# A change to a kernel

A Trainium2 kernel in raw Bass. Each change is traced through the code before it is run; then its result is given, and at the end why.

## The inputs

From the reference program:

~~~python
kernel_name = 'mk_vit_tower_d2_tok_img1024_r4_d8ce14'
~~~

The reference program's inputs, by name, type and shape:

~~~text
x: float32 [16, 3, 96, 96]
L0_tok_W_lin: float32 [256, 768]
L0_tok_b_lin: float32 [256]
L0_tok_class_token: float32 [1, 1, 256]
L0_tok_position_embeddings: float32 [1, 37, 256]
L0_attn_w_q: float32 [256, 1024]
L0_attn_w_k: float32 [256, 1024]
L0_attn_w_v: float32 [256, 1024]
L0_attn_w_o: float32 [1024, 256]
L0_attn_rel_bias_table: float32 [32, 16]
L0_ffn_router_w: float32 [7, 256]
L0_ffn_w_gate: float32 [7, 256, 1024]
L0_ffn_w_up: float32 [7, 256, 1024]
L0_ffn_w_down: float32 [7, 1024, 256]
L0_ffn_sw_gate: float32 [1, 256, 1024]
L0_ffn_sw_up: float32 [1, 256, 1024]
L0_ffn_sw_down: float32 [1, 1024, 256]
L1_attn_W_delta: float32 [256, 256]
L1_attn_b_delta: float32 [256]
L1_attn_W_value: float32 [256, 256]
L1_attn_b_value: float32 [256]
L1_ffn_W_r: float32 [256, 256]
L1_ffn_W_k: float32 [256, 256]
L1_ffn_W_v: float32 [256, 256]
L1_ffn_mu_r: float32 [256]
L1_ffn_mu_k: float32 [256]
~~~

## The kernel

This version passes the check below. Parts that the changes do not touch are left out, as marked.

~~~python
import math
from contextlib import ExitStack
import numpy as np
import concourse.bass as bass
from concourse import mybir
F32 = mybir.dt.float32
F32R = mybir.dt.float32r
ACT = mybir.ActivationFunctionType
ALU = mybir.AluOpType
AX = mybir.AxisListType
P = 128
B = 16
PATCH = 16
GRID = 96 // PATCH
NP = GRID * GRID
T = NP + 1
N = B * T
D = 256
KD = D // P
# ... lines 20 to 23 left out
INNER = HEADS * DH
HP = INNER // P
HID = 1024
KH = HID // P
E = 7
NX = E + 1
C = 2
NC = N // C
BC = B // C
NPC = BC * NP
PAIRS = B // 2
PPC = PAIRS // C
NT = 640
# ... lines 37 to 41 left out
VR = T2 + T
SC = 8 * T2
SLOTS = 256
ST = SLOTS // P
W1 = KD * HID
BUCKETS = 32
EPS = 1e-5
MC = [(0, 0), (1, 0), (0, 1), (1, 1)]
# ... lines 50 to 60 left out
FRONT = 12
BACK = KH * C - FRONT
YROWS = E * SLOTS
def pat(a, off, *dims):
    return bass.AP(a.tensor, a.offset + off, [list(a.ap[0])] + [list(d) for d in dims])
def vit_tower(nc, patches, w_lin, par, const, table, w_q, w_k, w_v, w_o, w_gate, w_up, w_down, w_l1, out):
    ctx = ExitStack()
    with ctx:
# ... lines 69 to 72 left out
        ws = sb("w_stage", 3 * W1)
        vreg = sb("v_region", PAIRS * INNER)
        hT = sb("hT", KD * N)
        xnf = sb("xn_f32", KD * NT)
# ... lines 77 to 92 left out
        wh = sb("w_hi", 3 * W1, F32R)
        wl = sb("w_lo", 3 * W1, F32R)
        cr = sb("c_region", 2 * HP * N, F32R)
        xh = sb("xn_hi", KD * NT, F32R)
        xl = sb("xn_lo", KD * NT, F32R)
# ... lines 98 to 101 left out
        patch_s = vreg[:, 0:PW]
        wlin_s = vreg[:, PW:PW + KF * D]
        patch_h, patch_l = cr[:, 0:PW], cr[:, PW:2 * PW]
        v_all = vreg[:, :]
        def v_half(pair, n):
            return v_all[0:VR, pair * INNER + n * 512:pair * INNER + (n + 1) * 512]
# ... lines 108 to 114 stand in the diff
        def xg(e):
            o = 2 * KH * SLOTS + (e % 2) * 2 * G
            return cr[:, o:o + G], cr[:, o + G:o + 2 * G]
        r0 += 4 * G
        bh_h, bh_l = cr[:, r0:r0 + BACK * NC], cr[:, r0 + BACK * NC:r0 + 2 * BACK * NC]
        r0 += 2 * BACK * NC
        assert r0 <= 2 * HP * N
        silu_g, prod_g = sreg[:, 0:2 * G], sreg[:, 2 * G:4 * G]
        L1W = 5 * KD * D
# ... lines 124 to 130 stand in the diff
        place, slot_w = stat[:, 0:TT], stat[:, 8:8 + ST]
        yw_h, yw_l = xg(E)
        def hot(st, c, n0=0, n1=NC):
            return (xh, xl)[st][:, c * NT + n0:c * NT + n1]
# ... lines 135 to 137 left out
        r1 = L1W + 4 * KD * N
        assert rx + (E + 2) * G + TT * D <= r1 and E * N <= rx + E * G
        rcb = cb[:, CB_R:CB]
# ... lines 141 to 151 stand in the diff
        route = sreg[:, 4 * G + 2 * NC:3072]
        ex, sel = route[:, 0:35], route[:, 265:305]
        bias_q = ptb[:, 0:HEADS * T]
# ... lines 155 to 163 left out
        s = {n: sem(n) for n in (
            "d_par d_const d_table d_l1 d_out "
            "const_set pad_set gap_set bias_mm bias_ev d_bias tok_hi tok_lo tok_mm cls_set h_ready "
            "ln_mean ln_xc ln_sq ln_var ln_log ln_rs ln_xn ln_hi ln_lo "
            "v_mm v_ev_act v_ev_dve q_mm k_mm q_ev k_ev sc_mm sc_ev maxed shifted expd summed recip normed "
            "pt_mm pt_ev ctx_mm ctx_hi ctx_lo wo_mm "
            "d_zero d_rows d_x1 d_x2 xt_mm xt_ok sel_set pos_mm count_set rows_set acc_ok acc1_ok "
            "g_mm g_silu g_mul g_hi g_lo xg_mm g_xh g_xl g_y y_ok r_scaled mixed spread_mm hot_ok slot_ok yw_hi yw_lo merged "
# ... lines 172 to 179 stand in the diff
        w_lo = [sem(f"w_lo{i}") for i in range(3)]
        HALVES = ("g0", "u0", "g1", "u1")
        PARTS = HALVES + ("dn",)
        d_e = {n: sem(f"d_{n}") for n in PARTS}
        hi_e = {n: sem(f"hi_{n}") for n in PARTS}
        lo_e = {n: sem(f"lo_{n}") for n in PARTS}
        d_y = [sem(f"d_y{i}") for i in range(2)]
        d_back = [sem(f"d_back{t}") for t in range(TT)]
        def bank(k, cols=512, off=0):
            return ps[:, k, off:off + cols]
        def chunk(a, c, width=N):
            return pat(a, c * NC, [width, KD], [1, NC])
# ... lines 192 to 221 left out
        def _(sp):
            for i in range(3):
                for o, x, n in ((wlin_s, w_lin, KF * D // 3), (patch_s, patches, PW // 3)):
                    sp.dma_start(o[:, i * n:(i + 1) * n], x[:, i * n:(i + 1) * n]).then_inc(d_patch[i], 16)
            sp.dma_start(pb[:], par).then_inc(s["d_par"], 16)
            sp.dma_start(cb[:], const).then_inc(s["d_const"], 16)
            sp.dma_start(tb[0:BUCKETS, :], table).then_inc(s["d_table"], 16)
# ... lines 229 to 232 left out
            sp.dma_start(part(2).rearrange("p (k n) -> p k n", k=KD), rows(w_v, KD)).then_inc(d_w[2], 16)
            sp.dma_start(part(1).rearrange("p (k n) -> p k n", k=KD), rows(w_k, KD)).then_inc(d_w[1], 16)
            sp.dma_start(part(0).rearrange("p (k n) -> p k n", k=KD), rows(w_q, KD)).then_inc(d_w[0], 16)
            sp.wait_ge(w_lo[2], 1)
            sp.wait_ge(s["up_lo"], 1)
            sp.dma_start(part(2).rearrange("p (k n) -> p k n", k=HP), rows(w_o, HP)).then_inc(d_w[2], 16)
            sp.wait_ge(s["bias_ev"], 2)
            sp.wait_ge(s["gap_set"], 1)
            for b2 in range(2):
                sp.dma_start(bias[b2 * RT:b2 * RT + T, :], bias_q[0:T, :]).then_inc(s["d_bias"], 16)
# ... lines 243 to 256 left out
            def reload(n, e, rows=KH):
                sp.wait_ge(lo_e[n], e)
                load(n, e, rows)
            sp.wait_ge(w_lo[0], 1)
            sp.wait_ge(s["up_lo"], 3)
            load("g0", 0)
            sp.wait_ge(w_lo[1], 1)
            sp.wait_ge(s["up_lo"], 2)
# ... lines 265 to 267 left out
            sp.wait_ge(w_lo[2], 2)
# ... lines 269 to 272 left out
            sp.wait_ge(s["d_rows"], 16 * 2 * TT)
            sp.dma_start(x_rows[:, 0:G].rearrange("p (s n) -> p s n", s=ST),
                         xrows[0:SLOTS, :].rearrange("(s p) n -> p s n", p=P)).then_inc(s["d_x1"], 16)
            sp.dma_start(x_rows[:, G:E * G].rearrange("p (s n) -> p s n", n=D),
# ... lines 277 to 280 left out
                reload("dn", e)
                for n in HALVES:
                    reload(n, e + 1)
# ... lines 284 to 292 stand in the diff
                             chunk(tmp[5], c)).then_inc(s["d_out"], 16)
            sp.wait_ge(s["d_out"], 16 * C)
        @block.gpsimd
        def _(pool):
# ... lines 297 to 300 left out
            for a in (xnf, xh, xl):
                g.memset(pat(a[:], N, [NT, KD], [1, NT - N]).bitcast(F32), 0.0).then_inc(s["pad_set"], 1)
            g.memset(bias[0:QR, :], 0.0).then_inc(s["gap_set"], 1)
            g.memset(sreg[0:QR, 0:3 * SC], 0.0).then_inc(s["gap_set"], 1)
            def half_low(n, e):
                pool.wait_ge(hi_e[n], e + 1)
                g.tensor_tensor(piece(wl, n), piece(ws, n), piece(wh, n).bitcast(F32),
                                ALU.subtract).then_inc(lo_e[n], 1)
            def down_low(e, rows=KH):
                pool.wait_ge(hi_e["dn"], e + 1)
                g.tensor_tensor(piece(wl, "dn", rows), piece(ws, "dn", rows), piece(wh, "dn", rows).bitcast(F32),
                                ALU.subtract).then_inc(lo_e["dn"], 1)
            for p in (2, 1, 0):
                r = slice(p * W1 + W1 // 2, (p + 1) * W1)
                pool.wait_ge(w_hi[p], 2 if p == 2 else 1)
                if p == 0:
                    pool.wait_ge(s["ln_lo"], 1)
                g.tensor_tensor(wl[:, r], ws[:, r], wh[:, r].bitcast(F32), ALU.subtract).then_inc(s["up_lo"], 1)
            for t in range(2 * HP + 1):
# ... lines 320 to 324 left out
                if t >= 1:
# ... lines 326 to 328 left out
                    g.tensor_tensor(sc, sc, pat(stat[0:QR, :], (u % 3) * 24 + 16, [1, 8], [0, T]),
                                    ALU.mult).then_inc(s["normed"], 1)
# ... lines 331 to 337 left out
            pool.wait_ge(hi_e["u1"], 1)
# ... lines 339 to 343 left out
            w.then_inc(lo_e["u1"], 1)
# ... lines 345 to 373 left out
            with pool.Else():
                def dense_expert(e):
# ... lines 376 to 381 left out
                    def low(u):
                        pool.wait_ge(s["hid_hi"], e * 16 + (u + 1 - BACK))
                        g.tensor_tensor(hid_l[:, (u % 4) * NC:(u % 4 + 1) * NC],
                                        wprod_b[:, (u % 2) * NC:(u % 2 + 1) * NC],
                                        hid_h[:, (u % 4) * NC:(u % 4 + 1) * NC].bitcast(F32),
                                        ALU.subtract).then_inc(s["hid_lo"], 1)
# ... lines 388 to 397 left out
                    g.tensor_copy(cbe, cbc[:, bass.ds((e - 1) * N, N)]).then_inc(s["cbe_set"], 1)
# ... lines 399 to 417 left out
                g.tensor_tensor(tmp[5][:, r], hT[:, r], tmp[2][:, r], ALU.add).then_inc(s["out0_ok"], 1)
        @block.scalar
        def _(act):
# ... lines 421 to 448 left out
            def high(L, c):
                act.wait_ge(s["ln_xn"], 2 * L + c + 1)
                a.activation(chunk(xh[:], c, NT), chunk(xnf[:], c, NT), ACT.Copy).then_inc(s["ln_hi"], 1)
# ... lines 452 to 510 left out
            def piece_high(n, e, rows=KH):
                act.wait_ge(d_e[n], e * 16 + 16)
                a.activation(piece(wh, n, rows), piece(ws, n, rows), ACT.Copy).then_inc(hi_e[n], 1)
            def shared_down_high(i, done):
                h = slice(2 * W1 + i * W1 // 2, 2 * W1 + (i + 1) * W1 // 2)
                act.wait_ge(d_e["dn"], 16)
                a.activation(wh[:, h], ws[:, h], ACT.Copy).then_inc(done, 1)
# ... lines 518 to 532 left out
            def shared_high(u):
                act.wait_ge(s["gate_mul"], u + 1)
                if u >= 4:
                    act.wait_ge(s["dn_mm"], u - 3)
                a.activation(hid_h[:, (u % 4) * NC:(u % 4 + 1) * NC], prod_b[:, (u % 2) * NC:(u % 2 + 1) * NC],
                             ACT.Copy).then_inc(s["hid_hi"], 1)
            def tokens_copy(i):
                n0, n1, b, o = XT[i]
                act.wait_ge(s["xt_mm"], i + 1)
                a.activation(xt_f[:, n0 * P:n1 * P], bank(b, (n1 - n0) * P, o), ACT.Copy).then_inc(s["xt_ok"], 1)
# ... lines 543 to 565 left out
            def rows_high(e):
                act.wait_ge(s["xg_mm"], e)
                src = bank(0) if e == 1 else pat(bank(4), SLOTS, [512, KD], [1, SLOTS])
                a.activation(xg(e)[0], src, ACT.Copy).then_inc(s["g_xh"], 1)
            rows_high(1)
            act.wait_ge(s["gu_mm"], FRONT)
            piece_high("g1", 1)
# ... lines 573 to 583 stand in the diff
                             ACT.Silu).then_inc(s["b_silu"], 1)
            def back_high(i):
                act.wait_ge(s["b_mul"], i + 1)
                a.activation(bh_h[:, i * NC:(i + 1) * NC], prod_k[:, (i % 2) * NC:(i % 2 + 1) * NC],
                             ACT.Copy).then_inc(s["b_hi"], 1)
            def scale_second(t):
                n = tokens(t)
                act.wait_ge(d_back[t], 32)
                a.activation(back1[0:n, t * D:(t + 1) * D], back1[0:n, t * D:(t + 1) * D], ACT.Copy,
# ... lines 593 to 600 left out
            def dense_expert(e):
                def high(u):
                    act.wait_ge(s["weighted"], e * 16 + (u - 13))
                    act.wait_ge(s["dn_mm"], e * 16 + (u - 3 - BACK))
                    a.activation(hid_h[:, (u % 4) * NC:(u % 4 + 1) * NC], wprod_b[:, (u % 2) * NC:(u % 2 + 1) * NC],
                                 ACT.Copy).then_inc(s["hid_hi"], 1)
# ... lines 607 to 612 left out
            with act.If(act.value_load(count_i[0:1, 0:1]) <= SLOTS):
                def gathered_expert(e):
# ... lines 615 to 619 left out
                    def high(i):
                        act.wait_ge(s["g_mul"], x * 4 + (i + 1))
                        a.activation(gh_h[:, i * G:(i + 1) * G], prod_g[:, (i % 2) * G:(i % 2 + 1) * G],
                                     ACT.Copy).then_inc(s["g_hi"], 1)
# ... lines 624 to 629 left out
                    high(1)
                    piece_high("u0", e + 1)
                    silu(2)
                    high(2)
                    silu(3)
                    if not final:
# ... lines 636 to 642 stand in the diff
                        piece_high("u1", e + 1)
                    if e == 1:
                        weight_exponentials()
                    act.wait_ge(s["g_y"], e)
                    if final:
                        act.wait_ge(s["slot_ok"], 2)
                        for st in range(ST):
                            a.activation(yw_h[:, st * D:(st + 1) * D], bank(4 + st, D), ACT.Copy,
                                         scale=slot_w[:, st:st + 1]).then_inc(s["yw_hi"], 1)
                        piece_high("dn", NX, KH // 2)
# ... lines 653 to 656 left out
                    a.activation(y_s[:, o:o + D], bank(4, D), ACT.Copy).then_inc(s["y_ok"], 1)
# ... lines 658 to 661 left out
                for e in range(1, NX):
                    gathered_expert(e)
                back_silu(0)
                back_silu(1)
# ... lines 666 to 677 stand in the diff
                    act.wait_ge(s["gate_mul"], e * 16 - BACK)
                    for n in HALVES:
                        piece_high(n, e)
                    act.wait_ge(s["dn_mm"], e * 16 - BACK)
# ... lines 682 to 684 left out
                with act.Fori(2, NX) as e:
                    all_high(e)
                    dense_expert(e)
                act.wait_ge(s["gate_mul"], NX * 16 - BACK)
                piece_high("g0", NX)
                piece_high("u0", NX)
# ... lines 691 to 711 stand in the diff
                    r = slice(m * N + c * NC, m * N + (c + 1) * NC)
                    act.wait_ge(s["ra_sig"], 4 * c + m + 1)
                    a.activation(tmp[2][:, r], tmp[0][:, r], ACT.Copy, scale=-1.0, bias=1.0).then_inc(s["ra_sig"], 1)
            def previous(c):
                act.wait_ge(s["ln_xn"], 8 + 2 * c)
                for m in range(KD):
# ... lines 718 to 734 stand in the diff
                    act.wait_ge(s["rk_mm"], 4 * c + 3 + m)
                    a.activation(tmp[0][:, m * N + c * NC:m * N + (c + 1) * NC], bank(4 + i, NC),
                                 ACT.Sigmoid).then_inc(s["r_sig"], 1)
            deltas(0)
            deltas(1)
# ... lines 740 to 760 stand in the diff
            v = nc.vector
            chain = [0]
            def link(ins):
# ... lines 764 to 766 left out
            def sub(o, x, hi):
                return v.tensor_tensor(o, x, hi.bitcast(F32), ALU.subtract)
            def w_low(p, n):
                return sub(wl[:, p * W1:p * W1 + n], ws[:, p * W1:p * W1 + n],
                           wh[:, p * W1:p * W1 + n]).then_inc(w_lo[p], 1)
            for k in range(KF):
                for j, (o, x, h, n) in enumerate(((wl, wlin_s, wh, D), (patch_l, patch_s, patch_h, B * NP))):
                    r = slice(k * n, (k + 1) * n)
                    dve.wait_ge(s["tok_hi"], 2 * k + j + 1)
                    sub(o[:, r], x[:, r], h[:, r]).then_inc(s["tok_lo"], 1)
# ... lines 777 to 779 left out
            v.tensor_copy(pat(hT[:], 0, [N, KD], [T, B]),
                          pat(small[:], 0, [1, KD], [0, B])).then_inc(s["cls_set"], 1)
# ... lines 782 to 792 left out
            def normal(L, c):
                dve.wait_ge(s["ln_rs"], 2 * L + c + 1)
                v.tensor_tensor(chunk(xnf[:], c, NT), chunk(xc[:], c), pat(rstd[:], c * NC, [0, KD], [1, NC]),
                                ALU.mult).then_inc(s["ln_xn"], 1)
            def low(L, c):
                dve.wait_ge(s["ln_hi"], 2 * L + c + 1)
                sub(chunk(xl[:], c, NT), chunk(xnf[:], c, NT), chunk(xh[:], c, NT)).then_inc(s["ln_lo"], 1)
# ... lines 800 to 888 left out
            def rank_experts(t0, t1):
                n = t1 - t0
                jj, ee = ([8, n], [0, E], [1, E]), ([8, n], [1, E], [0, E])
                three = ([49, n], [E, E], [1, E])
# ... lines 893 to 957 left out
            for u in range(FRONT):
                r = slice((u % 2) * NC, (u % 2 + 1) * NC)
                dve.wait_ge(s["silu_ok"], u + 1)
                if u >= 2:
                    dve.wait_ge(s["hid_hi"], u - 1)
                    dve.wait_ge(s["hid_lo"], u - 1)
                v.tensor_tensor(prod_b[:, r], silu_b[:, r], bank(2 * (u % 2) + 1, NC),
                                ALU.mult).then_inc(s["gate_mul"], 1)
# ... lines 966 to 989 left out
                if u == 10:
                    dve.wait_ge(s["dn_mm"], KH)
                    add_shared(0, s["acc_ok"])
                    add_shared(1, s["acc_ok"])
            def rows_low(e):
                x_h, x_l = xg(e)
                dve.wait_ge(s["g_xh"], e)
                src = bank(0) if e == 1 else pat(bank(4), SLOTS, [512, KD], [1, SLOTS])
                sub(pat(x_l, 0, [SLOTS, KD], [1, SLOTS]), pat(src, 0, [SLOTS, KD], [1, SLOTS]) if e == 1 else src,
                    pat(x_h, 0, [SLOTS, KD], [1, SLOTS])).then_inc(s["g_xl"], 1)
            rows_low(1)
            piece_low("g1", 1)
            def back_mul(i):
# ... lines 1003 to 1007 left out
                v.tensor_tensor(prod_k[:, r], silu_k[:, r], bank(2 * (i % 2) + 1, NC), ALU.mult).then_inc(s["b_mul"], 1)
# ... lines 1009 to 1012 left out
            def weigh(t):
# ... lines 1014 to 1016 left out
                v.scalar_tensor_tensor(out=back0[0:n, o:o + D], in0=back0[0:n, o:o + D],
                                       scalar=tok_w[0:n, t:t + 1], in1=back1[0:n, o:o + D],
                                       op0=ALU.mult, op1=ALU.add).then_inc(s["mixed"], 1)
            def back():
                back_mul(0)
                back_mul(1)
                for i in range(BACK):
# ... lines 1024 to 1032 stand in the diff
                    dve.wait_ge(s["weighted"], e * 16 + (u - 15))
                    r = slice((u % 2) * NC, (u % 2 + 1) * NC)
                    v.tensor_tensor(prod_b[:, r], silu_b[:, r], bank(2 * (u % 2) + 1, NC),
                                    ALU.mult).then_inc(s["gate_mul"], 1)
            link(v.tensor_scalar(small[:, 4:8], pb[:, PB_MUR:PB_MUR + 4], -1.0, 1.0, ALU.mult, ALU.add))
            linked = chain[0]
            with dve.If(dve.value_load(count_i[0:1, 0:1]) <= SLOTS):
# ... lines 1040 to 1055 left out
                def gathered_expert(e):
                    x, final = e - 1, e == E
                    def gate(i):
                        dve.wait_ge(s["g_silu"], x * 4 + (i + 1))
                        v.tensor_tensor(pat(prod_g, (i % 2) * G, [SLOTS, 2], [1, SLOTS]),
                                        pat(silu_g, (i % 2) * G, [SLOTS, 2], [1, SLOTS]),
                                        pat(bank(2 * (i % 2)), SLOTS, [512, 2], [1, SLOTS]),
                                        ALU.mult).then_inc(s["g_mul"], 1)
                    def low(i):
                        dve.wait_ge(s["g_hi"], x * 4 + (i + 1))
                        sub(gh_l[:, i * G:(i + 1) * G], prod_g[:, (i % 2) * G:(i % 2 + 1) * G],
                            gh_h[:, i * G:(i + 1) * G]).then_inc(s["g_lo"], 1)
# ... lines 1068 to 1079 left out
                    low(2)
# ... lines 1081 to 1085 left out
                    if final:
                        piece_low("u0", NX)
                    low(3)
                    if final:
# ... lines 1090 to 1096 stand in the diff
                    if final:
                        dve.wait_ge(s["slot_ok"], 2)
                        for st in range(ST):
                            dve.wait_ge(s["yw_hi"], st + 1)
                            r = slice(st * D, (st + 1) * D)
                            v.scalar_tensor_tensor(out=yw_l[:, r], in0=bank(4 + st, D), scalar=slot_w[:, st:st + 1],
                                                   in1=yw_h[:, r].bitcast(F32), op0=ALU.mult,
                                                   op1=ALU.subtract).then_inc(s["yw_lo"], 1)
                        weigh(2)
                        dve.wait_ge(hi_e["dn"], NX + 1)
                        sub(piece(wl, "dn", KH // 2), piece(ws, "dn", KH // 2),
                            piece(wh, "dn", KH // 2)).then_inc(lo_e["dn"], 1)
# ... lines 1109 to 1120 left out
                back_low(0)
                back_low(1)
                weigh(3)
# ... lines 1124 to 1138 stand in the diff
                add_merged(0, 1)
                add_merged(1, 1)
                normal(2, 0)
            with dve.Else():
# ... lines 1143 to 1146 left out
                dve.wait_ge(s["xg_mm"], 1)
# ... lines 1148 to 1156 left out
                with dve.Fori(2, NX) as e:
                    for n in ("g0", "g1"):
                        piece_low(n, e)
                    dve.wait_ge(hi_e["dn"], e + 1)
                    sub(piece(wl, "dn"), piece(ws, "dn"), piece(wh, "dn")).then_inc(lo_e["dn"], 1)
                    dense_expert(e)
                piece_low("g0", NX)
                dve.wait_ge(s["moe_mm"], KD)
# ... lines 1165 to 1187 stand in the diff
                dve.wait_ge(s["ra_sig"], 4 * c + 4)
                return v.memset(pat(tmp[2], c * NC, [N, KD], [T, BC]), 0.0)
            def states(c):
                for m in range(KD):
                    r = slice(m * N + c * NC, m * N + (c + 1) * NC)
                    w = v.tensor_tensor_scan(tmp[3][:, r], tmp[2][:, r], tmp[1][:, r], 0.0, ALU.mult, ALU.add)
                return w
            def add_states(c):
                for m in range(KD):
                    r = slice(m * N + c * NC, m * N + (c + 1) * NC)
                    v.tensor_tensor(hT[:, r], hT[:, r], tmp[3][:, r], ALU.add).then_inc(s["h_ready"], 1)
            def normal_spread(c):
                dve.wait_ge(s["ln_rs"], 7 + c)
                for m in range(KD):
                    v.tensor_tensor(pat(xnf[:], m * XW + c * BC * (T + 1) + 1, [T + 1, BC], [1, T]),
                                    pat(xc[:], m * N + c * NC, [T, BC], [1, T]),
                                    pat(rstd[:], c * NC, [T, BC], [1, T]), ALU.mult).then_inc(s["ln_xn"], 1)
            def mix(c, k):
                dve.wait_ge(s["ln_xn"], 8 + 2 * c)
                for m in range(KD):
                    j = 2 * k + m
                    dve.wait_ge(s["mix_mul"] if k else s["mixr_mul"], 2 * c + m + 1)
                    v.scalar_tensor_tensor(out=pat(tmp[2 + k], m * N + c * NC, [T, BC], [1, T]),
                                           in0=pat(xnf[:], m * XW + c * BC * (T + 1) + 1, [T + 1, BC], [1, T]),
# ... lines 1212 to 1233 stand in the diff
            normal_spread(0)
# ... lines 1235 to 1256 stand in the diff
                    link(w)
                    v.tensor_tensor(tmp[5][:, r], hT[:, r], tmp[2][:, r], ALU.add).then_inc(s["out_ok"], 1)
        @block.tensor
        def _(pe):
            mm = nc.tensor.matmul
            def three(o, a_h, a_l, b_h, b_l, start, stop):
                mm(o, a_h, b_h, start=start, stop=False)
                mm(o, a_h, b_l, start=False, stop=False)
                return mm(o, a_l, b_h, start=False, stop=stop)
            def keep_clock(n, b=3):
                for _ in range(n):
                    mm(bank(b, P), zero[:], zero[:], start=True, stop=True)
            pe.wait_ge(s["const_set"], 3)
            keep_clock(15)
            for k in range(KF):
                pe.wait_ge(s["tok_lo"], 2 * k + 2)
                for i, (m, c) in enumerate(MC):
                    w_ = slice(k * D + m * P, k * D + (m + 1) * P)
                    x_ = slice(k * NP * B + c * NPC, k * NP * B + (c + 1) * NPC)
# ... lines 1276 to 1279 left out
            def mean(L, c):
                pe.wait_ge(s["h_ready"], 4 * L + 2 * c + 2)
                for k in range(KD):
                    w = mm(mean_bank(L, c), ones[:], hT[:, k * N + c * NC:k * N + (c + 1) * NC],
                           start=(k == 0), stop=(k == KD - 1))
                w.then_inc(s["ln_mean"], 1)
            def variance(L, c):
                pe.wait_ge(s["ln_sq"], 2 * L + c + 1)
                for k in range(KD):
                    w = mm(var_bank(L, c), ones[:], sq[:, k * N + c * NC:k * N + (c + 1) * NC],
                           start=(k == 0), stop=(k == KD - 1))
                w.then_inc(s["ln_var"], 1)
# ... lines 1292 to 1307 left out
            def value(pair, n):
# ... lines 1309 to 1314 left out
                for k in range(KD):
                    x_h, x_l = (x[:, k * NT + i * T:k * NT + i * T + VR] for x in (xh, xl))
# ... lines 1317 to 1324 left out
            def project(hp, c, j):
                n = 2 * hp + c
                if n >= 2:
                    pe.wait_ge(s["q_ev"] if j == 0 else s["k_ev"], n)
                for k in range(KD):
                    w_ = slice(j * W1 + k * INNER + hp * P, j * W1 + k * INNER + (hp + 1) * P)
                    x_ = slice(k * NT + c * NC, k * NT + (c + 1) * NC)
                    w = three(bank(qk_bank(n) + j, NC), wh[:, w_], wl[:, w_], xh[:, x_], xl[:, x_], k == 0, k == KD - 1)
                w.then_inc(s["q_mm"] if j == 0 else s["k_mm"], 1)
# ... lines 1334 to 1339 left out
            def output(m, c, k0, k1):
                for k in range(k0, k1):
                    w_ = slice(2 * W1 + k * D + m * P, 2 * W1 + k * D + (m + 1) * P)
                    x_ = slice(k * N + c * NC, k * N + (c + 1) * NC)
# ... lines 1344 to 1415 left out
            def gate_up(e, u):
# ... lines 1417 to 1420 left out
                for q in range(2):
                    for k in range(KD):
                        w_ = slice(q * W1 + k * HID + j * P, q * W1 + k * HID + (j + 1) * P)
                        x_ = slice(k * NT + c * NC, k * NT + (c + 1) * NC)
# ... lines 1425 to 1427 left out
            def down(e, u, first=False):
# ... lines 1429 to 1431 left out
                x_ = slice((u % 4) * NC, (u % 4 + 1) * NC)
# ... lines 1433 to 1485 left out
            for u in range(2, FRONT):
                if u == KH // 2:
                    half_ready(1, 0)
                if u == KH:
                    pe.wait_ge(s["ln_lo"], 4)
# ... lines 1491 to 1498 left out
                if u == 6:
                    pe.wait_ge(lo_e["dn"], 1)
# ... lines 1501 to 1510 left out
            def back_gate_up(i):
                if i >= 2:
                    pe.wait_ge(s["b_mul"], i - 1)
                for q in range(2):
                    for k in range(KD):
                        w_ = slice(q * W1 + k * HID + i * P, q * W1 + k * HID + (i + 1) * P)
                        x_ = slice(k * NT + NC, k * NT + 2 * NC)
# ... lines 1518 to 1520 left out
            def back_down(j):
                if j == 0:
                    pe.wait_ge(lo_e["dn"], NX + 1)
                pe.wait_ge(s["b_lo"], j + 1)
                for m in range(KD):
                    w_ = slice(2 * W1 + j * D + m * P, 2 * W1 + j * D + (m + 1) * P)
                    x_ = slice(j * NC, (j + 1) * NC)
# ... lines 1528 to 1536 left out
            def dense_expert(e):
# ... lines 1538 to 1541 left out
                for u in range(2, 16):
                    gate_up(e, u)
                    if u == 2:
                        pe.wait_ge(lo_e["dn"], e + 1)
# ... lines 1546 to 1551 stand in the diff
                    for t in range(TT):
                        w = mm(bank(4 + t // 4, tokens(t), (t % 4) * P), pat(a, first + t * step, [0, P]),
                               ident[:, 0:tokens(t)], start=True, stop=True)
                    w.then_inc(s["spread_mm"], 1)
                def merge(c):
                    pe.wait_ge(s["yw_lo"], ST)
                    pe.wait_ge(s["mixed"], TT if c else 3)
# ... lines 1559 to 1569 left out
                def gathered_expert(e):
                    x = e - 1
                    x_h, x_l = xg(e)
                    def gate_up(i):
# ... lines 1574 to 1577 left out
                        for jj in range(2):
                            j = 2 * i + jj
                            for q in range(2):
                                for k in range(KD):
                                    w_ = slice(q * W1 + k * HID + j * P, q * W1 + k * HID + (j + 1) * P)
                                    x_ = slice(k * SLOTS, (k + 1) * SLOTS)
# ... lines 1584 to 1615 left out
                    pe.wait_ge(lo_e["dn"], e + 1)
# ... lines 1617 to 1633 left out
                back_gate_up(3)
                mean(2, 0)
                back_down(2)
# ... lines 1637 to 1642 stand in the diff
                pe.wait_ge(s["comb_set"], 2)
                pe.wait_ge(s["g_xl"], 1)
                for i in range(KD):
                    mm(bank(4 + i, NC), zero[:], xnf[:, 0:NC], start=True, stop=False)
                for e in range(E):
                    if e >= 2:
                        pe.wait_ge(s["cb_ev"], 2 * (e - 1))
                    for t in range(TT):
                        w = mm(ps[:, 2 * (e % 2) + t // 4, (t % 4) * P:(t % 4 + 1) * P],
# ... lines 1652 to 1654 left out
                with pe.Fori(1, NX) as e:
                    dense_expert(e)
                for i in range(KD):
                    mm(bank(4 + i, P), zero[:], ident, start=False, stop=True).then_inc(s["moe_mm"], 1)
                half_ready(0, NX)
                pe.wait_ge(s["gate_mul"], NX * 16 - BACK)
# ... lines 1661 to 1710 stand in the diff
    a = np.abs(rp)
    far = exact + (np.log(np.maximum(a, 1).astype(np.float32) / np.float32(exact))
                   / np.float32(math.log(128 / exact)) * np.float32(half - exact)).astype(np.int32)
# ... lines 1714 to 1727 left out
def kernel(**inputs):
# ... lines 1729 to 1740 left out
    last = [tiles(x[n].T) for n in ("L1_attn_W_delta", "L1_attn_W_value", "L1_ffn_W_r", "L1_ffn_W_k", "L1_ffn_W_v")]
# ... lines 1742 to 1763 left out
~~~

## The check

Each version is built for the chip and then run in the instruction-level simulator with its race detector on. The run must end, and the outputs must be finite and agree with the reference within bounds. A version can fail by a data race, a semaphore race, a deadlock, NaN or inf, wrong values, a read of memory that it has not written, or a refusal by the build. The simulator fills memory that was never written with NaN and refuses most reads of bytes that still belong to an earlier tile.

## Change 1, to the kernel above

~~~diff
--- before.py
+++ after.py
@@ -108,7 +108,6 @@
         ctx_h, ctx_l = cr[:, 0:HP * N], cr[:, HP * N:2 * HP * N]
         HR = 4 * NC
         hid_h, hid_l = cr[:, 0:HR], cr[:, HR:2 * HR]
-        xk_h, xk_l = cr[:, 0:KD * N], cr[:, KD * N:2 * KD * N]
         gh_h, gh_l = cr[:, 0:KH * SLOTS], cr[:, KH * SLOTS:2 * KH * SLOTS]
         G = KD * SLOTS
         r0 = 2 * KH * SLOTS
@@ -124,7 +123,6 @@
         XW = B * (T + 1)
         rx = TT * D
         xt_f, x_rows = vreg[:, 0:rx], vreg[:, rx:rx + E * G]
-        l1_s = vreg[:, rx:rx + L1W]
         cbc = vreg[:, 0:E * N]
         y_s = vreg[:, rx + E * G:rx + (E + 2) * G]
         back0, back1 = xt_f, vreg[:, rx + (E + 2) * G:rx + (E + 2) * G + TT * D]
@@ -141,11 +139,9 @@
         comb, count = vreg[:, r1:r1 + 40], vreg[:, r1 + 40:r1 + 41]
         row_f, tok_w = vreg[:, r1 + 41:r1 + 51], vreg[:, r1 + 56:r1 + 66]
         L1AT = (HID // 2, HID + HID // 2, W1 + HID // 2, W1 + HID + HID // 2)
-        def last_part(i):
-            if i < 4:
-                return wh[:, L1AT[i]:L1AT[i] + KD * D], wl[:, L1AT[i]:L1AT[i] + KD * D]
-            x_h, x_l = xg(NX)
-            return x_h[:, 0:KD * D], x_l[:, 0:KD * D]
+        def last_w(i, k, m):
+            o = (L1AT[i] if i < 4 else 2 * W1 + KH // 2 * D) + k * D + m * P
+            return ws[:, o:o + P]
         tmp = [vreg[:, o:o + KD * N] for o in [L1W + k * KD * N for k in range(4)] + [0, KD * N]]
         silu_k, prod_k = ptb[:, 2 * NC:4 * NC], sreg[:, 4 * G:4 * G + 2 * NC]
         silu_b, prod_b, wprod_b = (sreg[:, k * 2 * NC:(k + 1) * 2 * NC] for k in range(3))
@@ -172,8 +168,8 @@
             "b_mm b_silu b_mul b_hi b_lo b_dn "
             "rt_mm rt_shift rt_exp dve_chain comb_set cb_mm cb_ev "
             "up_lo dn0_hi dn0_lo gu_mm silu_ok gate_mul "
-            "weighted cbe_set hid_hi hid_lo dn_mm moe_mm l1_hi l1_lo ra_mm ra_sig "
-            "mix_mul mixr_mul mix_ok mix_hi mix_lo rk_mm r_sig k_relu k_sq k_hi k_lo vv_mm gated out_ok out0_ok").split()}
+            "weighted cbe_set hid_hi hid_lo dn_mm moe_mm ra_mm ra_sig "
+            "mix_mul mixr_mul mix_ok rk_mm r_sig k_relu k_sq vv_mm gated out_ok out0_ok").split()}
         d_patch = [sem(f"d_patch{i}") for i in range(3)]
         d_w = [sem(f"d_w{i}") for i in range(3)]
         w_hi = [sem(f"w_hi{i}") for i in range(3)]
@@ -284,9 +280,13 @@
             reload("dn", E)
             reload("g0", NX)
             reload("u0", NX)
-            sp.wait_ge(s["xg_mm"], E - 1)
-            sp.dma_start(l1_s, w_l1).then_inc(s["d_l1"], 16)
+            sp.wait_ge(lo_e["g1"], NX)
+            sp.wait_ge(lo_e["u1"], NX)
+            sp.dma_start(pat(ws[:], L1AT[0], [HID, 4], [1, KD * D]),
+                         w_l1[:, 0:4 * KD * D].rearrange("p (i n) -> p i n", i=4)).then_inc(s["d_l1"], 16)
             reload("dn", NX, KH // 2)
+            sp.dma_start(ws[:, 2 * W1 + KH // 2 * D:2 * W1 + KH // 2 * D + KD * D],
+                         w_l1[:, 4 * KD * D:L1W]).then_inc(s["d_l1"], 16)
             for c in range(C):
                 sp.wait_ge(s["out_ok"] if c else s["out0_ok"], KD)
                 sp.dma_start(out.rearrange("(m p) n -> p m n", p=P)[:, :, c * NC:(c + 1) * NC],
@@ -573,11 +573,6 @@
             piece_high("u1", 1)
             act.wait_ge(s["dn_mm"], FRONT)
             piece_high("dn", 1)
-            def last_high(*parts):
-                act.wait_ge(s["d_l1"], 16)
-                for i in parts:
-                    r = slice(i * KD * D, (i + 1) * KD * D)
-                    a.activation(last_part(i)[0], l1_s[:, r], ACT.Copy).then_inc(s["l1_hi"], 1)
             def back_silu(i):
                 act.wait_ge(s["b_mm"], i + 1)
                 a.activation(silu_k[:, (i % 2) * NC:(i % 2 + 1) * NC], bank(2 * (i % 2), NC),
@@ -636,7 +631,6 @@
                         piece_high("g1", e + 1)
                     high(3)
                     if final:
-                        last_high(0, 1, 2)
                         for t in range(3):
                             scale_second(t)
                     else:
@@ -666,12 +660,10 @@
                 back_high(0)
                 scale_second(3)
                 back_high(1)
-                last_high(3)
                 back_silu(2)
                 scale_second(4)
                 back_high(2)
                 back_silu(3)
-                last_high(4)
                 back_high(3)
             with act.Else():
                 def all_high(e):
@@ -691,21 +683,18 @@
                 act.wait_ge(s["dn_mm"], NX * 16 - BACK)
                 piece_high("dn", NX, KH // 2)
                 back()
-                last_high(*range(5))
             def sigmoid_tables():
                 a.preload_act_table_set("sigmoid_and_others")
             log_exp_tables()
             square(2, 0)
             root(2, 0)
-            high(2, 0)
             square(2, 1)
             root(2, 1)
             sigmoid_tables()
-            high(2, 1)
             def deltas(c):
                 for m in range(KD):
                     i = KD * c + m
-                    act.wait_ge(s["ra_mm"], 2 * i + 1)
+                    act.wait_ge(s["ra_mm"], 4 * c + m + 1)
                     a.activation(tmp[0][:, m * N + c * NC:m * N + (c + 1) * NC], bank(4 + i, NC), ACT.Sigmoid,
                                  bias=pb[:, PB_BD + m:PB_BD + m + 1]).then_inc(s["ra_sig"], 1)
                 for m in range(KD):
@@ -718,17 +707,10 @@
                     a.activation(pat(tmp[1], m * N + c * NC, [T, BC], [1, T]),
                                  pat(xnf[:], m * XW + c * BC * (T + 1), [T + 1, BC], [1, T]),
                                  ACT.Copy, scale=small[:, 6 + m:7 + m]).then_inc(s["mix_mul"], 1)
-            def mix_high(c, k, mixed):
-                act.wait_ge(s["mix_ok"], mixed)
-                a.activation(chunk((xh[:, 0:KD * N], xk_h)[k], c), chunk(tmp[2 + k], c),
-                             ACT.Copy).then_inc(s["mix_hi"], 1)
             def relu_first(c):
                 act.wait_ge(s["rk_mm"], 4 * c + 2)
                 a.activation(chunk(tmp[1], c), pat(bank(2 * c), 0, [512, KD], [1, NC]),
                              ACT.Relu).then_inc(s["k_relu"], 1)
-            def relu_high(c):
-                act.wait_ge(s["k_relu"], c + 1)
-                a.activation(chunk(xk_h, c), chunk(tmp[1], c), ACT.Square).then_inc(s["k_hi"], 1)
             def receptance(c):
                 for m in range(KD):
                     i = KD * c + m
@@ -740,21 +722,14 @@
             log_exp_tables()
             square(3, 0)
             root(3, 0)
-            act.wait_ge(s["l1_lo"], 5)
             previous(0)
             square(3, 1)
-            mix_high(0, 1, 2)
             root(3, 1)
-            mix_high(0, 0, 4)
+            relu_first(0)
             previous(1)
-            relu_first(0)
-            mix_high(1, 1, 6)
-            relu_high(0)
-            mix_high(1, 0, 8)
             sigmoid_tables()
             receptance(0)
             relu_first(1)
-            relu_high(1)
             receptance(1)
         @block.vector
         def _(dve):
@@ -1024,9 +999,6 @@
                     back_low(i)
                     if i + 2 < BACK:
                         back_mul(i + 2)
-            def last_low(i):
-                dve.wait_ge(s["l1_hi"], i + 1)
-                sub(last_part(i)[1], l1_s[:, i * KD * D:(i + 1) * KD * D], last_part(i)[0]).then_inc(s["l1_lo"], 1)
             def dense_expert(e):
                 for u in range(16):
                     dve.wait_ge(s["silu_ok"], e * 16 + (u + 1 - BACK))
@@ -1090,7 +1062,6 @@
                         v.tensor_reduce(slot_w, pat(sq[:], 0, [N, ST], [1, N]), AX.X, ALU.add).then_inc(s["slot_ok"], 1)
                         for t in range(2):
                             weigh(t)
-                        last_low(0)
                     else:
                         piece_low("g1", e + 1)
                     dve.wait_ge(s["g_y"], e)
@@ -1124,15 +1095,11 @@
                 dve.wait_ge(s["merged"], 1)
                 add_merged(0, 0)
                 add_merged(1, 0)
-                last_low(1)
-                last_low(2)
                 back_mul(2)
                 weigh(4)
                 back_low(2)
                 back_mul(3)
-                last_low(3)
                 back_low(3)
-                last_low(4)
                 centre(2, 0)
                 dve.wait_ge(s["b_dn"], BACK)
                 dve.wait_ge(s["merged"], 2)
@@ -1165,23 +1132,19 @@
                 add_shared(0, s["h_ready"])
                 add_shared(1, s["h_ready"])
                 back()
-                for i in range(5):
-                    last_low(i)
                 centre(2, 0)
                 normal(2, 0)
                 dve.wait_ge(s["b_dn"], BACK)
                 add_shared(2, s["h_ready"])
                 add_shared(3, s["h_ready"])
             centre(2, 1)
-            low(2, 0)
             normal(2, 1)
-            low(2, 1)
             def inject(c):
                 for m in range(KD):
                     i = KD * c + m
                     r = slice(m * N + c * NC, m * N + (c + 1) * NC)
                     dve.wait_ge(s["ra_sig"], 4 * c + m + 1)
-                    dve.wait_ge(s["ra_mm"], 2 * i + 2)
+                    dve.wait_ge(s["ra_mm"], 4 * c + 3 + m)
                     w = v.scalar_tensor_tensor(out=tmp[1][:, r], in0=bank(i, NC),
                                                scalar=pb[:, PB_BV + m:PB_BV + m + 1],
                                                in1=tmp[0][:, r], op0=ALU.add, op1=ALU.mult)
@@ -1212,22 +1175,15 @@
                                            scalar=pb[:, PB_MUR + j:PB_MUR + j + 1],
                                            in1=pat(tmp[(4, 1)[k]], m * N + c * NC, [T, BC], [1, T]),
                                            op0=ALU.mult, op1=ALU.add).then_inc(s["mix_ok"], 1)
-            def mix_low(c, k, highs):
-                dve.wait_ge(s["mix_hi"], highs)
-                sub(chunk((xl[:, 0:KD * N], xk_l)[k], c), chunk(tmp[2 + k], c),
-                    chunk((xh[:, 0:KD * N], xk_h)[k], c)).then_inc(s["mix_lo"], 1)
             def relu_square(c):
                 dve.wait_ge(s["k_relu"], c + 1)
+                dve.wait_ge(s["mix_ok"], 4 * c + 4)
                 v.tensor_tensor(chunk(tmp[4], c), chunk(tmp[1], c), chunk(tmp[1], c), ALU.mult).then_inc(s["k_sq"], 1)
-            def relu_low(c):
-                dve.wait_ge(s["k_sq"], c + 1)
-                dve.wait_ge(s["k_hi"], c + 1)
-                sub(chunk(xk_l, c), chunk(tmp[4], c), chunk(xk_h, c)).then_inc(s["k_lo"], 1)
             link(inject(0))
-            v.memset(pat(xnf[:], 0, [T + 1, KD * B]), 0.0)
             link(states(0))
             add_states(0)
             link(inject(1))
+            v.memset(pat(xnf[:], 0, [T + 1, KD * B]), 0.0)
             centre(3, 0)
             link(states(1))
             add_states(1)
@@ -1235,22 +1191,16 @@
             centre(3, 1)
             mix(0, 1)
             mix(0, 0)
-            mix_low(0, 1, 1)
             normal_spread(1)
-            mix_low(0, 0, 2)
+            relu_square(0)
             mix(1, 1)
             mix(1, 0)
-            mix_low(1, 1, 3)
-            relu_square(0)
-            relu_low(0)
-            mix_low(1, 0, 4)
             relu_square(1)
-            relu_low(1)
             for i, (m, c) in enumerate(MC):
                 r = slice(m * N + c * NC, m * N + (c + 1) * NC)
                 dve.wait_ge(s["r_sig"], i + 1)
                 dve.wait_ge(s["vv_mm"], i + 1)
-                w = v.tensor_tensor(tmp[2][:, r], tmp[0][:, r], bank(4 + i, NC), ALU.mult)
+                w = v.tensor_tensor(tmp[2][:, r], tmp[0][:, r], bank(i, NC), ALU.mult)
                 if c == 0:
                     w.then_inc(s["gated"], 1)
                 else:
@@ -1546,6 +1496,46 @@
                     down(e, u - 2)
                 down(e, 14)
                 down(e, 15)
+            def full(o, w_i, m, x, o0, width):
+                for k in range(KD):
+                    w = mm(o, last_w(w_i, k, m), x[:, k * width + o0:k * width + o0 + NC],
+                           start=(k == 0), stop=(k == KD - 1))
+                return w
+            def gates(c, w_i):
+                pe.wait_ge(s["ln_xn"], 5 + c)
+                for m in range(KD):
+                    i = KD * c + m
+                    full(bank(i + 4 * (w_i == 0), NC), w_i, m, xnf, c * NC, NT).then_inc(s["ra_mm"], 1)
+            def project(c, w_i, x, mixed):
+                pe.wait_ge(s["mix_ok"], mixed)
+                for m in range(KD):
+                    b = KD * c + m + (4 if w_i == 2 else 0)
+                    full(bank(b, NC), w_i, m, x, c * NC, N).then_inc(s["rk_mm"], 1)
+            def values(c):
+                pe.wait_ge(s["k_sq"], c + 1)
+                for m in range(KD):
+                    full(bank(KD * c + m, NC), 4, m, tmp[4], c * NC, N).then_inc(s["vv_mm"], 1)
+            def last_layer():
+                pe.wait_ge(s["b_mul"], BACK)
+                mean(2, 1)
+                pe.wait_ge(s["d_l1"], 32)
+                gates(0, 0)
+                variance(2, 1)
+                gates(0, 1)
+                gates(1, 0)
+                gates(1, 1)
+                mean(3, 0)
+                keep_clock(6, 1)
+                variance(3, 0)
+                mean(3, 1)
+                keep_clock(8, 1)
+                variance(3, 1)
+                project(0, 3, tmp[3], 2)
+                project(0, 2, tmp[2], 4)
+                values(0)
+                project(1, 3, tmp[3], 6)
+                project(1, 2, tmp[2], 8)
+                values(1)
             pe.wait_ge(s["count_set"], 1)
             with pe.If(pe.value_load(count_i[0:1, 0:1]) <= SLOTS):
                 def spread(a, first, step):
@@ -1637,6 +1627,7 @@
                 merge(1)
                 variance(2, 0)
                 back_down(3)
+                last_layer()
             with pe.Else():
                 pe.wait_ge(s["gate_mul"], FRONT)
                 pe.wait_ge(s["acc_ok"], 2)
@@ -1661,50 +1652,7 @@
                 back()
                 mean(2, 0)
                 variance(2, 0)
-            pe.wait_ge(s["b_mul"], BACK)
-            keep_clock(4)
-            mean(2, 1)
-            keep_clock(7)
-            def last(w, k, m):
-                return [x[:, k * D + m * P:k * D + (m + 1) * P] for x in last_part(w)]
-            variance(2, 1)
-            pe.wait_ge(s["l1_lo"], 5)
-            for i, (m, c) in enumerate(MC):
-                pe.wait_ge(s["ln_lo"], 5 + c)
-                for w_i, b in ((0, 4 + i), (1, i)):
-                    for k in range(KD):
-                        x_ = slice(k * NT + c * NC, k * NT + (c + 1) * NC)
-                        w = three(bank(b, NC), *last(w_i, k, m),
-                                  xh[:, x_], xl[:, x_], k == 0, k == KD - 1)
-                    w.then_inc(s["ra_mm"], 1)
-            mean(3, 0)
-            keep_clock(6, 1)
-            variance(3, 0)
-            mean(3, 1)
-            keep_clock(8, 1)
-            variance(3, 1)
-            keep_clock(2, 1)
-            def project(c, w_i, a_h, a_l, low):
-                pe.wait_ge(s["mix_lo"], low)
-                for m in range(KD):
-                    b = KD * c + m + (4 if w_i == 2 else 0)
-                    for k in range(KD):
-                        x_ = slice(k * N + c * NC, k * N + (c + 1) * NC)
-                        w = three(bank(b, NC), *last(w_i, k, m),
-                                  a_h[:, x_], a_l[:, x_], k == 0, k == KD - 1)
-                    w.then_inc(s["rk_mm"], 1)
-            project(0, 3, xk_h, xk_l, 1)
-            project(0, 2, xh, xl, 2)
-            project(1, 3, xk_h, xk_l, 3)
-            project(1, 2, xh, xl, 4)
-            for i, (m, c) in enumerate(MC):
-                pe.wait_ge(s["r_sig"], i + 1)
-                pe.wait_ge(s["k_lo"], c + 1)
-                for k in range(KD):
-                    x_ = slice(k * N + c * NC, k * N + (c + 1) * NC)
-                    w = three(bank(4 + i, NC), *last(4, k, m),
-                              xk_h[:, x_], xk_l[:, x_], k == 0, k == KD - 1)
-                w.then_inc(s["vv_mm"], 1)
+                last_layer()
 def bucket_onehot():
     rp = 36 - np.arange(100)
     half, exact = BUCKETS // 2, BUCKETS // 4
~~~

### Trace

1. The diff, in order.
   - `xk_h/xk_l`, `l1_s`, `last_part` go. `last_w` reads fp32 weights straight from `ws`.
   - The semaphores l1_hi/lo, mix_hi/lo, k_hi, k_lo go.
   - SP: the w_l1 load goes to `ws` (two DMAs, d_l1 = 32) instead of `vreg`.
   - ACT: `last_high`, `high(2,*)`, `mix_high`, `relu_high` go. The `deltas` wait is renumbered and `relu_first(0)` moves before `previous(1)`.
   - DVE: `last_low`, `low(2,*)`, `mix_low`, `relu_low` go. `relu_square` gains a mix_ok wait, the xnf memset moves behind `inject(1)`, and the final product reads `bank(i)`.
   - PE: `last_layer()` runs in both branches, with `gates`, `project` and `values` as fp32 matmuls.

2. Addresses of the new weights. W1 = 2·1024 = 2048, so L1AT = (512, 1536, 2560, 3584): step 1024 = HID, which matches `pat(ws[:], L1AT[0], [HID, 4], [1, KD * D])`, 512 wide each. These are the g1 and u1 halves. Part 4 goes to 2·W1 + 4·256 = 5120..5632, inside the second half of dn; `reload("dn", NX, KH // 2)` fills only 4096..5120. `last_w` uses the same offsets plus k·D + m·P (max 256+128+128 = 512). Both DMAs keep partitions in dim 0. The five parts are delta, value, r, k, v, matching indices 0 to 4.

3. Does the DMA overwrite `ws` bytes still being split? lo_e counts one per expert e = 0..7, so `sp.wait_ge(lo_e["g1"], NX)` at 8 follows expert 7's low part, and each low waits for its high (`hi_e[n], e + 1`). Same for u1. Part 4 follows `reload("dn", NX, ...)`, which waits lo_e["dn"] >= 8. The back phase has BACK = 16-12 = 4 column blocks, i.e. columns 0..511 of each k: g0 and u0 only. No later split touches the loaded bytes.

4. Can SP stall now that it waits on g1/u1 instead of xg_mm? The g1 low with argument 7 is `piece_low("g1", e + 1)` in expert 6; it needs only the g1 load for 7, which the SP loop issued earlier. The dense loop reaches 7 as well. After that, dn for NX loads as before. No cycle appears.

5. d_l1: two DMAs of 16; PE waits 32, which only both complete can give. The Trainium skill's DMA page says only the full count means that the data landed; here the full count of both is awaited.

6. `gates`, counts. ra_mm: gates(0,0) 1,2; gates(0,1) 3,4; gates(1,0) 5,6; gates(1,1) 7,8. `deltas` waits 4c+m+1 = 1,2 and 5,6 on banks 4+i: correct. `inject` waits 4c+3+m = 3,4 and 7,8 on banks i: correct. The input wait 5+c on ln_xn: normals give 1..4 for two layers, then 5 and 6. fp32 operands are legal, as `mean` already multiplies `ones` by fp32 `hT` at width 296.

7. xnf is now read by PE; who overwrites it? normal(2,1) writes chunk 1 while gates(0) reads chunk 0, columns 0..295 against 296..591 of each 640. The pad memset crosses both chunks, but now sits after `link(inject(1))`, which waited ra_mm 8, so every gate matmul has finished. normal_spread comes later still. ACT's `previous` waits ln_xn 8, incremented after the memset with the linked `states(1)` between. Its move closes the hazard.

8. `project`, counts. mix_ok: mix(0,1) 2, mix(0,0) 4, mix(1,1) 6, mix(1,0) 8. The calls wait 2, 4, 6, 8 with tmp[3], tmp[2], tmp[3], tmp[2]; k=1 writes tmp[3], so they match. rk_mm goes 2,4,6,8: `relu_first` at 2 and 6 reads banks 2c, 2c+1; `receptance` at 3,4,7,8 reads 4+i. Both match `b`.

9. tmp[4] serves `mix(c,0)` as in1 and then `relu_square(c)` as output. `mix_ok >= 4c+4` gives 4 and 8, i.e. both m of mix(c,0). tmp[1] chunk c is overwritten by `relu_first(c)`, after rk_mm 4c+2, hence after mix(c,1) read it. Chunks 0 and 1 are disjoint for `previous(1)`.

10. Deadlock on the new order? DVE: mix(0,0), normal_spread(1) (needs root(3,1), which ACT issues before relu_first(0)), relu_square(0) (needs relu_first(0), needs rk_mm 2, needs mix_ok 2). ACT then runs previous(1) with ln_xn 10 from normal_spread(1). PE's values(0) waits k_sq 1, before project(1,3). DVE's mix(1,1) waits previous(1). All advance.

11. `values` writes banks 0,1 after k_sq 1 (relu read done), banks 2,3 after k_sq 2. vv_mm runs 1..4 over i = 2c+m, and DVE reads bank(i). The product overwrites tmp[2], which project(c,2) m=1 reads even after r_sig for m=0. But vv_mm i+1 comes from a later matmul, and the Trainium skill's TensorE page says that matmuls complete in program order. Closed.

12. vreg overlaps: tmp[0] 2560..3744 lies over x_rows, tmp[2] from 4928 over y_s and back1. Their last readers (PE gathers, row DMAs, `weigh`) precede ln_xn 5 or the gates in PE order. tmp[4] over back0 is written after the merges.

13. Banks of statistics. gates(0,0) writes 4,5 while centre(2,1) may read mean_bank(2,1); gates(0,1) writes 0,1 while root(2,1) may read var_bank(2,1); project(0,2) writes 4,5 without ordering behind root(3,1), which mix_high used to give. The definitions are left out. Constraints: mean(2,0) and variance(2,0) run beside banks 0..3 and 6,7, hence 4,5; mean(2,1) waits b_mul BACK, which frees 0..3, and old project(0,3) on 0,1 already ran unordered with root(3,1), so var there is not 0,1. Banks 2,3 for c=1 fit all of this, and gates(1,1) reaches them only after ln_xn 6. Nothing printed shows a conflict.

14. Weighing: counts, addresses and lifetimes agree. `project` is redefined after its attention uses. The riskiest new access is PE reading xnf and the `ws` halves, closed by the moved memset and by `wait_ge(s["d_l1"], 32)`. The unseen statistics banks leave a residual chance of a bank conflict. The forecast is a pass.

Verdict before the run: it passes the check (chance of passing: 79 in 100).

### Result

The version passed the check. It also gave the right result on a Trainium2 chip.

## Why change 1 passed

A near version failed with a data race:

~~~text
RaceCondition: Single-core race (core 0)
WRITE(v_region) without proper synchronization with prior op READ(v_region) which is DVE instruction #351, but this WRITE is only synchronized with DVE instructions through #350.
[cut]
~~~

From that version to this one:

~~~diff
--- before.py
+++ after.py
@@ -1178,4 +1178,5 @@
             def relu_square(c):
                 dve.wait_ge(s["k_relu"], c + 1)
+                dve.wait_ge(s["mix_ok"], 4 * c + 4)
                 v.tensor_tensor(chunk(tmp[4], c), chunk(tmp[1], c), chunk(tmp[1], c), ALU.mult).then_inc(s["k_sq"], 1)
             link(inject(0))
~~~

The change drops `mix_high`, and with it an ordering that lay on another engine. In the kernel before it, ACT issued `mix_high(0, 0, 4)` before `relu_first(0)` and `mix_high(1, 0, 8)` before `relu_first(1)`, so `k_relu` implied that `mix(c, 0)` had finished.

Now `relu_first(c)` waits only `rk_mm` at 4c+2, which `project(c, 3, ...)` gives after mix_ok 2 or 6. That covers `mix(c, 1)` but not `mix(c, 0)`, which reads `tmp[4]` as in1. `relu_square(c)` then writes `tmp[4]`. The line that keeps it right is `dve.wait_ge(s["mix_ok"], 4 * c + 4)`: each mix adds 2, so 4 and 8 mean that both m of `mix(c, 0)` are done.

The near version lacks only this line, and its message reports a WRITE to v_region, where `tmp` lies, ordered through DVE #350 but not after the read #351. The message does not name the writer; the one-line repair shows that it is the write of `relu_square`. The numbers fit `relu_square(0)` against the first `mix(0, 0)` instruction, with `mix(0, 1)` covered.

The deciding rule comes from the message and the repair together: the checker did not count issue order on the Vector queue as protection for this same-engine write after a read. The Trainium skill's VectorE page measures, for consecutive Vector instructions without a semaphore, only the read-after-write case. The near version on a chip: not run.

The trace in hindsight. Step 9 decided it: it pairs `mix(c, 0)`'s read of tmp[4] with the new mix_ok wait, at 4 and 8. It does not say that the removed `mix_high` had given this order, although step 13 notes the same loss for the banks.



Step 13 rests on left-out lines, since the mean and variance banks are inferred. The u1 part of steps 3 and 4 rests partly on unseen calls, and step 12 on an unprinted TT. The pass settles that the simulated run met no bank conflict and no hang, and the chip run gave the right result; it does not show which banks the statistics use.

To carry over. When a removed instruction on another engine had waited for a reader, check whether a later write to that reader's buffer got its order only through that wait, even where reader and writer share the Vector queue.
